# A change to a kernel

A Trainium2 kernel in Tile for eight cores. Each change is traced through the code before it is run; then its result is given, and at the end why.

## The inputs

From the reference program:

~~~python
kernel_name = 'mk_prb_d2_jaxref_r4_8b3d3a'
~~~

The reference program's inputs, by name, type and shape, before any split over the cores:

~~~text
L0_attn_x: bfloat16 [8, 1024, 256]
L0_attn_Wq: bfloat16 [256, 256]
L0_attn_Wk: bfloat16 [256, 256]
L0_attn_Wv: bfloat16 [256, 256]
L0_attn_Wo: bfloat16 [256, 256]
L0_ffn_W_gate: bfloat16 [256, 8]
L0_ffn_b_gate: bfloat16 [8]
L0_ffn_W1: bfloat16 [8, 256, 256]
L0_ffn_b1: bfloat16 [8, 256]
L0_ffn_W2: bfloat16 [8, 256, 256]
L0_ffn_b2: bfloat16 [8, 256]
L1_attn_Wq: bfloat16 [256, 256]
L1_attn_Wk: bfloat16 [256, 256]
L1_attn_Wv: bfloat16 [256, 256]
L1_attn_Wo: bfloat16 [256, 256]
L1_attn_bo: bfloat16 [256]
L1_ffn_We: bfloat16 [8, 256, 256]
L1_ffn_be: bfloat16 [8, 256]
L1_ffn_Wg: bfloat16 [256, 8]
L1_ffn_bg: bfloat16 [8]
~~~

## The kernel

This version passes the check below.

~~~python
from concourse import mybir, bass
AF = mybir.ActivationFunctionType
ALU = mybir.AluOpType
bf = mybir.dt.bfloat16
f32 = mybir.dt.float32
u32 = mybir.dt.uint32
SUM_MIN, SUM_MAX = 1e-8, 1e8
def input_shard_spec():
    return {"L0_attn_x": (("core_a", "core_b", "hbm"), None, None)}
class K:
    def __init__(self, tc, ins, out):
        self.tc, self.nc, self.ins, self.out = tc, tc.nc, ins, out
    def consts(self):
        nc, cp = self.nc, self.cp
        ident = self.ident = cp.tile([128, 128], bf, name="ident")
        nc.gpsimd.memset(ident[:], 1.0)
        nc.gpsimd.affine_select(ident[:], ident[:], pattern=[[-1, 128]], compare_op=ALU.is_equal, fill=0.0, base=0, channel_multiplier=1)
        par = cp.tile([128, 4], f32, name="par")
        self.half = cp.tile([128, 2], f32, name="half")
        nc.gpsimd.memset(par[:], 1.0)
        nc.gpsimd.affine_select(par[:], par[:], pattern=[[-32, 4]], compare_op=ALU.is_ge, fill=0.0, base=0, channel_multiplier=1)
        nc.gpsimd.affine_select(par[:], par[:], pattern=[[32, 4]], compare_op=ALU.is_ge, fill=0.0, base=15, channel_multiplier=-1)
        nc.vector.reduce_sum(self.half[:, 0:1], par[:], axis=mybir.AxisListType.X)
        nc.vector.tensor_scalar(self.half[:, 1:2], self.half[:, 0:1], -1.0, 1.0, op0=ALU.mult, op1=ALU.add)
        self.mhalf = cp.tile([128, 4], f32, name="mhalf")
        nc.gpsimd.memset(self.mhalf[:], -0.5)
        self.iota = cp.tile([128, 8], f32, name="iota")
        self.V, self.Vp = [], []
        for l in range(2):
            self.Vp.append(cp.tile([128, 8, 288], bf, name=f"V{l}"))
            self.V.append(self.Vp[l][:, :, 0:272].rearrange("p t (h d) -> p t h d", d=17))
        nc.gpsimd.memset(self.V[0][:, :, :, 16:17], 1.0)
        nc.gpsimd.memset(self.Vp[0][:, :, 272:288], 0.0)
        self.wpad = []
        for l in range(2):
            w = cp.tile([128, 4, 128], bf, name=f"wpad{l}")
            self.wpad.append(w)
    def load(self):
        nc, cp, ins = self.nc, self.cp, self.ins
        self.x = []
        xv = ins["L0_attn_x"][0].rearrange("(i p) d -> p i d", p=128)
        for g in range(2):
            self.x.append(cp.tile([128, 4, 256], bf, name=f"x{g}"))
        stage = self.ep.tile([128, 25, 256], bf, name="stage", tag="ev")
        self.raw = {}
        def attn_w(l, i, n, eng):
            t = stage[:, 8 * l + 2 * i:8 * l + 2 * i + 2, :]
            eng.dma_start(out=t, in_=ins[f"L{l}_attn_{n}"][:, :].rearrange("(a p) m -> p a m", p=128))
            self.raw[n, l] = t
        nc.sync.dma_start(out=self.x[0][:, 0:2, :], in_=xv[:, 0:2, :])
        attn_w(0, 0, "Wq", nc.scalar)
        attn_w(0, 1, "Wk", nc.sync)
        nc.scalar.dma_start(out=self.x[0][:, 2:4, :], in_=xv[:, 2:4, :])
        attn_w(0, 2, "Wv", nc.sync)
        attn_w(0, 3, "Wo", nc.scalar)
        for i, n in enumerate(("Wq", "Wk", "Wv", "Wo")):
            attn_w(1, i, n, nc.sync)
        self.Wg, self.bg = [], []
        self.brow = []
        for l in range(2):
            self.Wg.append(cp.tile([128, 2, 8], bf, name=f"Wg{l}"))
            self.bg.append(cp.tile([128, 8], bf, name=f"bg{l}"))
            self.brow.append(cp.tile([128, 256], bf, name=f"brow{l}"))
        self.b1 = cp.tile([128, 8, 2], bf, name="b1")
        self.b2 = cp.tile([8, 256], bf, name="b2")
        self.W1 = cp.tile([128, 8, 2, 256], bf, name="W1")
        self.W2 = cp.tile([128, 8, 2, 256], bf, name="W2")
        self.We = cp.tile([128, 8, 2, 256], bf, name="We")
        self.bflat = stage[:].rearrange("p s m -> p (s m)")[:, 4096:4096 + 2056]
        self.bpad = stage[:, 16:24, :].rearrange("p e (a c) -> p e a c", c=128)
        def gate_w(l, wn, bn):
            nc.sync.dma_start(out=self.Wg[l][:], in_=ins[wn][:, :].rearrange("(a p) e -> p a e", p=128))
            nc.sync.dma_start(out=self.bg[l][:], in_=ins[bn][:].partition_broadcast(128))
        def big(t, n):
            v = ins[n][:, :, :].rearrange("e (a p) h -> p e a h", p=128)
            for q in range(4):
                nc.sync.dma_start(out=t[:, 2 * q:2 * q + 2], in_=v[:, 2 * q:2 * q + 2])
        gate_w(0, "L0_ffn_W_gate", "L0_ffn_b_gate")
        nc.sync.dma_start(out=self.b1[:], in_=ins["L0_ffn_b1"][:, :].rearrange("e (a p) -> p e a", p=128))
        nc.sync.dma_start(out=self.x[1][:], in_=xv[:, 4:8, :])
        big(self.W2, "L0_ffn_W2")
        nc.sync.dma_start(out=self.b2[:], in_=ins["L0_ffn_b2"][:, :])
        big(self.W1, "L0_ffn_W1")
        gate_w(1, "L1_ffn_Wg", "L1_ffn_bg")
        big(self.We, "L1_ffn_We")
    def idle_consts(self):
        nc = self.nc
        for e in range(8):
            nc.gpsimd.memset(self.iota[:, e:e + 1], float(e))
        for l in range(2):
            nc.gpsimd.memset(self.wpad[l][:], 0.0)
            nc.gpsimd.memset(self.wpad[l][:, :, 8:9], 1.0)
            nc.gpsimd.memset(self.brow[l][:], 0.0)
        nc.gpsimd.memset(self.V[1][:, :, :, 16:17], 1.0)
        nc.gpsimd.memset(self.Vp[1][:, :, 272:288], 0.0)
        nc.gpsimd.memset(self.bflat, 0.0)
    def late_consts(self):
        nc = self.nc
        while self.slot < 1:
            yield None
        diag = self.bflat.rearrange("p (e x) -> p e x", x=257)[:, :, 0:129:128]
        nc.gpsimd.tensor_copy(diag, self.b1[:])
        self.nb1 = self.cp.tile([128, 8, 2], f32, name="nb1")
        nc.vector.tensor_scalar(self.nb1[:], self.b1[:], -1.0, None, op0=ALU.mult)
        nc.sync.dma_start(out=self.brow[1][0:8, :], in_=self.ins["L1_ffn_be"][:, :])
        nc.sync.dma_start(out=self.brow[1][8:9, :], in_=self.ins["L1_attn_bo"][:].unsqueeze(0))
        self.late = True
    def gtile(self, shape, dt, name):
        return self.gp.tile(shape, dt, name=name, tag="g")
    def transpose_weights(self, l, names):
        nc = self.nc
        ps = self.sp1.tile([128, 2, 2, 256], bf, name="wT_ps", tag="Sl")
        for j, n in enumerate(names):
            raw = self.raw[n, l]
            for mb in range(2):
                for nb in range(2):
                    nc.tensor.transpose(ps[:, j, mb, nb * 128:(nb + 1) * 128], raw[:, nb, mb * 128:(mb + 1) * 128], self.ident[:])
        for j, n in enumerate(names):
            t = self.cp.tile([128, 2, 256], bf, name=f"{n}T{l}")
            nc.scalar.copy(t[:], ps[:, j])
            self.WT[n, l] = t
    def bias_prep(self):
        nc = self.nc
        while self.slot < 2 or not self.late:
            yield None
        bp = self.bpad
        ps = self.gtile([128, 256], f32, "b2ps")
        for e in range(8):
            for hb in range(2):
                nc.tensor.matmul(ps[:], bp[:, e, hb, :], self.W2[:, e, hb, :], start=(e + hb == 0), stop=(e == 7 and hb == 1))
            if e in (1, 3, 5):
                yield 0.53, 0.0
        nc.vector.tensor_tensor(self.brow[0][0:8, :], ps[0:8, :], self.b2[:], op=ALU.add)
        yield 0.53, 0.35
    def ln_proj(self, l, h):
        nc = self.nc
        g, o = h // 2, 2 * (h % 2)
        first = l == 0 and h == 0
        while l == 1 and (0, h) not in self.fdone or l == 0 and h > 1 and self.slot < (0, 0, 3, 9)[h]:
            yield None
        src = self.x[g] if l == 0 else self.r[0, g]
        st = self.sp.tile([128, 2, 6], f32, name="st")
        mv = self.sp.tile([128, 2, 2], f32, name="mv")
        ve = self.sp.tile([128, 2], f32, name="ve")
        rs = self.sp.tile([128, 2], f32, name="rs")
        xn = self.wp.tile([128, 2, 256], bf, name="xn")
        for i in range(2):
            nc.vector.bn_stats(st[:, i, :], src[:, o + i, :])
        for i in range(2):
            nc.vector.bn_aggr(mv[:, i, :], st[:, i, :])
        nc.vector.tensor_scalar(ve[:], mv[:, :, 1], 1e-5, None, op0=ALU.add)
        nc.gpsimd.tensor_tensor(rs[:], ve[:], self.mhalf[:, 0:2], op=ALU.pow)
        yield 0.0, 0.95
        yield from self.after(1)
        for i in range(2):
            nc.vector.tensor_scalar(xn[:, i, :], src[:, o + i, :], mv[:, i, 0:1], rs[:, i:i + 1], op0=ALU.subtract, op1=ALU.mult)
        yield 0.0, 0.52
        yield from self.after(1)
        ps = self.gtile([128, 2, 256], bf, "xT_ps")
        for i in range(2):
            for c in range(2):
                nc.tensor.transpose(ps[:, c, i * 128:(i + 1) * 128], xn[:, i, c * 128:(c + 1) * 128], self.ident[:])
        if h % 2 == 0:
            self.xT[l, g] = self.xp.tile([128, 2, 512], bf, name="xT")
        xT = self.xT[l, g][:, :, o * 128:(o + 2) * 128]
        nc.vector.tensor_copy(xT, ps[:])
        self.xdone.add((l, h))
        yield 0.27, 0.35
        yield from self.after(1)
        for f in range(2):
            fs = slice(f * 128, (f + 1) * 128)
            pqk = self.gtile([128, 2, 256], f32, "pqk")
            for j, n in enumerate(("Wq", "Wk")):
                for mb in range(2):
                    nc.tensor.matmul(pqk[:, j, :], self.WT[n, l][:, mb, fs], xT[:, mb, :], start=(mb == 0), stop=(mb == 1))
            q = self.qp.tile([128, 2, 256], bf, name="q")
            k = self.kp.tile([128, 256], bf, name="k")
            if first and f == 0:
                nc.vector.tensor_scalar(q[:, 0, :], pqk[:, 0, :], self.half[:, 0:1], None, op0=ALU.mult)
                nc.scalar.activation(q[:, 1, :], pqk[:, 0, :], AF.Copy, scale=self.half[:, 1:2])
            else:
                nc.vector.tensor_tensor(q[:], pqk[:, 0, :].unsqueeze(1).to_broadcast([128, 2, 256]), self.half[:].unsqueeze(2).to_broadcast([128, 2, 256]), op=ALU.mult)
            nc.vector.tensor_copy(k[:], pqk[:, 1, :])
            self.Q[l, h, f], self.Kt[l, h, f] = q, k
            yield 0.53, 0.95
        pv = self.gtile([128, 2, 256], f32, "pv")
        for j in range(2):
            for mb in range(2):
                nc.tensor.matmul(pv[:, j, :], xT[:, mb, j * 128:(j + 1) * 128], self.WT["Wv", l][:, mb, :], start=(mb == 0), stop=(mb == 1))
        nc.vector.tensor_copy(self.V[l][:, 2 * h:2 * h + 2, :, 0:16], pv[:].rearrange("p j (h d) -> p j h d", d=16))
        self.Vdone.add((l, h))
        yield 0.53, 0.6
    def slots_of(self, l, h):
        half = [(l, h, 2, 2 * h + 1)]
        full = [[(l, h, f, kb) for kb in [2 * h, *range(2 * h)]] for f in range(2)]
        return full[0] + full[1] + half if (l, h) == (0, 0) else half + full[0] + full[1]
    def scores(self, slot):
        nc = self.nc
        l, h, f, kb = slot
        S3 = self.Sp.tile([128, 3, 512], f32, name="S")
        S1 = self.sp1.tile([128, 512], f32, name="Sl", tag="Sl")
        for j, ff in enumerate((0, 1) if f == 2 else (f,)):
            K, Q = self.Kt[l, kb // 2, ff], self.Q[l, h, ff]
            for r in range(4):
                rr = slice(32 * r, 32 * r + 32)
                dst = S3[:, r, :] if r < 3 else S1[:]
                nc.tensor.matmul(dst[:, 256 * j:256 * j + 256] if f == 2 else dst, K[rr, (kb % 2) * 128:(kb % 2 + 1) * 128],
                                 Q[rr, :, 128:256] if f == 2 else Q[rr, :, :], start=True, stop=True, tile_position=(32 * r, 0))
        return S3, S1
    def exps(self, slot, S):
        nc = self.nc
        l, h, f, kb = slot
        p3 = self.pp.tile([128, 3, 512], bf, name="P")
        p1 = self.pp.tile([128, 1, 512], bf, name="Pl")
        nc.scalar.activation(p3[:], S[0][:], AF.Exp, scale=0.25)
        nc.scalar.activation(p1[:, 0, :], S[1][:], AF.Exp, scale=0.25)
        if kb >= 2 * h:
            for p, n in ((p3, 3), (p1, 1)):
                blocks = p[:].rearrange("p r (c q) -> p r c q", q=128)
                ap = blocks if f == 2 else blocks[:, :, 0:4:2, :]
                nc.gpsimd.affine_select(ap, ap, pattern=[[0, n], [0, 4 if f == 2 else 2], [1, 128]], compare_op=ALU.is_ge, fill=0.0, base=0, channel_multiplier=-1)
        return [p3[:, r, :] for r in range(3)] + [p1[:, 0, :]]
    def pv(self, l, h, f):
        nc = self.nc
        O = self.gtile([128, 2, 8, 32], f32, "O")
        order = [2 * h + 1, 2 * h, *range(2 * h)]
        first = True
        for i, kb in enumerate(order):
            part = kb == 2 * h + 1
            key = (l, h, 2 if part else f, kb)
            while key not in self.P or self.P[key][1] >= self.slot:
                yield None
            P = self.P[key][0]
            for qi in ((1,) if part else (0, 1)):
                for hh in range(8):
                    r, par = hh // 2, hh % 2
                    col = 256 * f + 128 * par if part else 256 * par + 128 * qi
                    hd = 17 * (8 * f + hh)
                    nc.tensor.matmul(O[:, qi, hh, :], P[r][:, col:col + 128], self.Vp[l][:, kb, hd:hd + 32],
                                     start=first, stop=(kb == order[-1]), skip_group_check=True)
                    first = False
            if i % 2 and kb != order[-1]:
                yield (0.58 if i == 1 else 0.77), 0.0
        la = self.lall[:, l, h, f]
        rl = self.sp.tile([128, 2, 8], f32, name="rl")
        if f == 0:
            self.osb[l, h] = self.op.tile([128, 2, 256], bf, name="osb")
        nc.vector.tensor_scalar(la, O[:, :, :, 16], 1e-12, None, op0=ALU.max)
        nc.vector.reciprocal(rl[:], la)
        nc.vector.tensor_tensor(self.osb[l, h][:, :, f * 128:(f + 1) * 128].rearrange("p q (h d) -> p q h d", d=16),
                                O[:, :, :, 0:16], rl[:].unsqueeze(3).to_broadcast([128, 2, 8, 16]), op=ALU.mult)
        yield (0.77 if h else 0.58), 0.7
    def attention(self):
        slots = [s for l in range(2) for h in range(4) for s in self.slots_of(l, h)]
        ready = lambda s: all((s[0], s[1], f) in self.Q for f in ((0, 1) if s[2] == 2 else (s[2],)))
        last = (1, 3, 1)
        self.need(lambda: ready(slots[0]))
        S = self.scores(slots[0])
        self.need(lambda: (0, 0) in self.Vdone)
        for n, slot in enumerate(slots):
            self.slot = n
            l, h, f, kb = slot
            self.P[slot] = self.exps(slot, S), n
            if n + 1 < len(slots):
                self.need(lambda: ready(slots[n + 1]))
                S = self.scores(slots[n + 1])
            if n == 2:
                self.pvq += [((0, 0, f), self.pv(0, 0, f)) for f in range(2)]
            elif (l, h) != (0, 0):
                end = slot[:3] == last and slots[n - 1][:3] != last if slot[:3] == last else f < 2 and slots[n + 1][:3] != slot[:3]
                if end:
                    self.pvq.append(((l, h, f), self.pv(l, h, f)))
            self.fill(1.0)
        self.slot += 1
        while self.pvq:
            if self.pump() is None:
                self.step(True)
    def gate(self, l, g):
        nc = self.nc
        while (l, 2 * g + 1) not in self.xdone:
            yield None
        xT = self.xT[l, g]
        ps = self.gtile([128, 4, 8], f32, "lg_ps")
        for i in range(4):
            for mb in range(2):
                nc.tensor.matmul(ps[:, i, :], xT[:, mb, i * 128:(i + 1) * 128], self.Wg[l][:, mb, :], start=(mb == 0), stop=(mb == 1))
        lg = self.sp.tile([128, 4, 8], f32, name="lg")
        nc.vector.tensor_tensor(lg[:], ps[:], self.bg[l][:].unsqueeze(1).to_broadcast([128, 4, 8]), op=ALU.add)
        mx = self.sp.tile([128, 4, 8], f32, name="mx")
        ix = self.sp.tile([128, 4, 8], u32, name="ix")
        yield 0.2, 0.15
        for i in range(4):
            nc.vector.max(mx[:, i, :], lg[:, i, :])
            nc.vector.max_index(ix[:, i, :], mx[:, i, :], lg[:, i, :])
            if i % 2:
                yield 0.0, 0.6
        ixf = self.sp.tile([128, 4, 2], f32, name="ixf")
        nc.vector.tensor_copy(ixf[:], ix[:, :, 0:2])
        if l == 0:
            gv = mx
        else:
            gv = self.sp.tile([128, 4, 2], f32, name="gv")
            d = self.sp.tile([128, 4], f32, name="d")
            ed = self.sp.tile([128, 4], f32, name="ed")
            nc.vector.tensor_tensor(d[:], mx[:, :, 1], mx[:, :, 0], op=ALU.subtract)
            nc.scalar.activation(ed[:], d[:], AF.Exp)
            yield 0.0, 0.2
            yield from self.after(1)
            nc.vector.tensor_scalar(d[:], ed[:], 1.0, None, op0=ALU.add)
            nc.vector.reciprocal(gv[:, :, 0], d[:])
            nc.vector.tensor_tensor(gv[:, :, 1], gv[:, :, 0], ed[:], op=ALU.mult)
            yield 0.0, 0.4
        oh = self.sp.tile([128, 4, 2, 8], f32, name="oh")
        nc.vector.tensor_tensor(oh[:], self.iota[:].unsqueeze(1).unsqueeze(1).to_broadcast([128, 4, 2, 8]),
                                ixf[:].unsqueeze(3).to_broadcast([128, 4, 2, 8]), op=ALU.is_equal)
        nc.vector.tensor_tensor(oh[:], oh[:], gv[:, :, 0:2].unsqueeze(3).to_broadcast([128, 4, 2, 8]), op=ALU.mult)
        wpad = self.wpad[l]
        nc.vector.tensor_tensor(wpad[:, :, 0:8], oh[:, :, 0, :], oh[:, :, 1, :], op=ALU.add)
        yield 0.0, 0.5
        yield from self.after(1)
        pt = self.gtile([128, 4, 128], bf, "wT2_ps")
        for i in range(4):
            nc.tensor.transpose(pt[:, i, :], wpad[:, i, :], self.ident[:])
        wT = self.wp.tile([128, 512], bf, name="wT")
        nc.vector.tensor_copy(wT[:], pt[:].rearrange("p i t -> p (i t)"))
        yield 0.27, 0.35
        before = {(0, 1): (0, 0), (1, 0): (0, 1), (1, 1): (1, 0)}.get((l, g))
        while before and self.hcnt.get(before) != 8:
            yield None
        dr = self.drp.tile([8, 512], bf, name=f"wd{l}{g}")
        nc.sync.dma_start(out=dr[:, :], in_=wT[0:8, :])
        wbc = self.bp.tile([128, 8, 512], bf, name="wbc")
        nc.sync.dma_start(out=wbc[:], in_=dr[:, :].partition_broadcast(128))
        self.wT[l, g], self.wbc[l, g], self.gslot[l, g] = wT, wbc, self.slot
        yield 0.0, 0.0
    def hidden(self, l, g):
        nc = self.nc
        before = {(1, 0): (0, 0), (1, 1): (0, 1)}.get((l, g))
        while (l, g) not in self.wbc or (self.slot < self.gslot[l, g] + 4 and not self.rush) or (before and self.rows.get(before, 0) < 4):
            yield None
        xT, wbc = self.xT[l, g], self.wbc[l, g]
        hs = self.hs[l, g] = self.hp.tile([128, 8, 2, 512], bf, name="hs")
        self.hcnt[l, g] = 0
        for e in range(8):
            if l == 0:
                for hb in range(2):
                    ph = self.gtile([128, 512], f32, "ph")
                    for mb in range(2):
                        nc.tensor.matmul(ph[:], self.W1[:, e, mb, hb * 128:(hb + 1) * 128], xT[:, mb, :], start=(mb == 0), stop=(mb == 1))
                    nc.vector.scalar_tensor_tensor(hs[:, e, hb, :], ph[:], self.nb1[:, e, hb:hb + 1], wbc[:, e, :], op0=ALU.max, op1=ALU.mult)
                    yield 0.53, 0.66
            else:
                nc.vector.tensor_tensor(hs[:, e], xT[:], wbc[:, e, :].unsqueeze(1).to_broadcast([128, 2, 512]), op=ALU.mult)
                yield 0.0, 0.6
            self.hcnt[l, g] = e + 1
    def moe(self, l, g):
        nc = self.nc
        while self.hcnt.get((l, g), 0) < (8 if l == 0 else 6):
            yield None
        hs, wT = self.hs[l, g], self.wT[l, g]
        W = self.W2 if l == 0 else self.We
        src = self.x[g] if l == 0 else self.r[0, g]
        r = self.r[l, g] = self.rp.tile([128, 4, 256], f32, name="r")
        for i in range(4):
            ts = slice(i * 128, (i + 1) * 128)
            py = self.gtile([128, 256], f32, "py")
            nc.tensor.matmul(py[:], wT[:, ts], self.brow[l][:], start=True, stop=False)
            for e in range(8):
                while self.hcnt[l, g] <= e:
                    yield None
                for hb in range(2):
                    nc.tensor.matmul(py[:], hs[:, e, hb, ts], W[:, e, hb, :], start=False, stop=(e == 7 and hb == 1))
                if e % 2 and e < 7:
                    yield 0.55, 0.0
            nc.vector.tensor_tensor(r[:, i, :], py[:], src[:, i, :], op=ALU.add)
            self.rows[l, g] = i + 1
            yield 0.55, 0.35
    def fin(self, l, h):
        nc = self.nc
        g, o = h // 2, 2 * (h % 2)
        while self.rows.get((l, g), 0) < o + 2:
            yield None
        yield from self.after(1)
        osb, r = self.osb[l, h], self.r[l, g]
        pt = self.gtile([128, 2, 2, 128], bf, "oT_ps")
        for c in range(2):
            for j in range(2):
                nc.tensor.transpose(pt[:, j, c, :], osb[:, j, c * 128:(c + 1) * 128], self.ident[:])
        oT = self.wp.tile([128, 2, 2, 128], bf, name="oT")
        nc.vector.tensor_copy(oT[:], pt[:])
        yield 0.27, 0.35
        yield from self.after(1)
        po = self.gtile([128, 2, 256], f32, "po")
        for j in range(2):
            for c in range(2):
                nc.tensor.matmul(po[:, j, :], oT[:, j, c, :], self.WT["Wo", l][:, c, :], start=(c == 0), stop=(c == 1))
        if l == 0:
            dst = r[:, o:o + 2, :]
        else:
            self.ob[h] = self.obp.tile([128, 514], bf, name="ob")
            dst = self.ob[h][:, 0:512].rearrange("p (i d) -> p i d", d=256)
            if h == 3 and self.guard:
                self.range_flag(self.ob[h][:, 512:514])
        nc.vector.tensor_tensor(dst, po[:], r[:, o:o + 2, :], op=ALU.add)
        self.fdone.add((l, h))
        yield 0.27, 0.6
        if l == 1:
            self.share(h)
            self.shared.add(h)
            yield 0.0, 0.0
    def range_flag(self, dst):
        nc = self.nc
        la = self.lall[:].rearrange("p l h f q e -> p (l h f q e)")
        ext = self.cp.tile([128, 2], f32, name="ext")
        bad = self.cp.tile([128, 2], f32, name="bad")
        nc.vector.tensor_reduce(ext[:, 0:1], la, axis=mybir.AxisListType.X, op=ALU.max)
        nc.vector.tensor_reduce(ext[:, 1:2], la, axis=mybir.AxisListType.X, op=ALU.min)
        nc.vector.tensor_scalar(bad[:, 0:1], ext[:, 0:1], SUM_MAX, None, op0=ALU.is_gt)
        nc.vector.tensor_scalar(bad[:, 1:2], ext[:, 1:2], SUM_MIN, None, op0=ALU.is_lt)
        nc.vector.tensor_copy(dst, bad[:])
    def any_flag(self, ev):
        nc = self.nc
        fl = self.cp.tile([128, 1], f32, name="fl")
        flb = self.cp.tile([128, 1], bf, name="flb")
        ones = self.cp.tile([128, 1], bf, name="ones")
        cnt = self.cp.tile([1, 1], mybir.dt.int32, name="cnt")
        nc.vector.memset(ones[:], 1.0)
        nc.vector.tensor_reduce(fl[:], ev[:, :, 512:514], axis=mybir.AxisListType.XY, op=ALU.max)
        nc.vector.tensor_copy(flb[:], fl[:])
        ps = self.gtile([1, 1], f32, "flag_ps")
        nc.tensor.matmul(ps[:], flb[:], ones[:], start=True, stop=True)
        nc.vector.tensor_copy(cnt[:], ps[:])
        return nc.values_load(cnt[0:1, 0:1], min_val=0, max_val=128)
    def share(self, h):
        tc, nc = self.tc, self.nc
        w = 514 if h == 3 and self.guard else 512
        ev = self.ep.tile([128, 8, w], bf, name="ev", tag="ev")
        with tc.collective(replica_groups=[list(range(8))], shared_outs=[ev[:]], sems=1) as cc:
            inc = cc.remote_dma_broadcast_einops(ev[:], self.ob[h][:, 0:w], remote_sem=cc.sems[0], repeat="R p c -> S p R c")
            cc.wait_inc(cc.sems[0], inc, acquire=[ev[:]])
        for i in range(2):
            t = 256 * h + 128 * i
            (nc.sync, nc.scalar)[i].dma_start(out=self.out[:, t:t + 128, :].rearrange("r p d -> p r d"), in_=ev[:, :, 256 * i:256 * i + 256])
        self.ev = ev
    def max_attention(self, l, h):
        nc = self.nc
        osb = self.osb[l, h] = self.op.tile([128, 2, 256], bf, name="osb")
        for qi in range(2):
            nk = 2 * h + qi + 1
            for f in range(2):
                O = self.gtile([128, 8, 32], f32, "O")
                first = True
                for hh in range(8):
                    r, par = hh // 2, hh % 2
                    rr = slice(32 * r, 32 * r + 32)
                    S = self.Sp.tile([128, 1024], f32, name="Sq")
                    for c in range(0, nk, 2):
                        w = min(256, 128 * (nk - c))
                        nc.tensor.matmul(S[:, 128 * c:128 * c + w], self.Q[l, h, f][rr, par, 128 * qi:128 * qi + 128],
                                         self.Kt[l, c // 2, f][rr, 0:w], start=True, stop=True, tile_position=(32 * r, 0))
                    n = 128 * nk
                    s = self.fp.tile([128, 1024], f32, name="s")
                    nc.vector.tensor_copy(s[:, 0:n], S[:, 0:n])
                    nc.gpsimd.affine_select(s[:, n - 128:n], s[:, n - 128:n], pattern=[[-1, 128]], compare_op=ALU.is_ge, fill=-1e30, base=0, channel_multiplier=1)
                    m = self.sp.tile([128, 1], f32, name="m")
                    nm = self.sp.tile([128, 1], f32, name="nm")
                    nc.vector.reduce_max(m[:], s[:, 0:n], axis=mybir.AxisListType.X)
                    nc.vector.tensor_scalar(nm[:], m[:], -0.25, None, op0=ALU.mult)
                    p = self.fp.tile([128, 1024], bf, name="p")
                    nc.scalar.activation(p[:, 0:n], s[:, 0:n], AF.Exp, bias=nm[:], scale=0.25)
                    pt = self.Tp.tile([128, 8, 128], bf, name="pt")
                    for kb in range(nk):
                        nc.tensor.transpose(pt[:, kb, :], p[:, 128 * kb:128 * kb + 128], self.ident[:])
                    pT = self.fp.tile([128, 8, 128], bf, name="pT")
                    nc.vector.tensor_copy(pT[:, 0:nk], pt[:, 0:nk])
                    hd = 17 * (8 * f + hh)
                    for kb in range(nk):
                        nc.tensor.matmul(O[:, hh, :], pT[:, kb, :], self.Vp[l][:, kb, hd:hd + 32], start=first, stop=(kb == nk - 1), skip_group_check=True)
                        first = False
                la = self.sp.tile([128, 8], f32, name="la")
                nc.vector.tensor_scalar(la[:], O[:, :, 16], 1e-12, None, op0=ALU.max)
                nc.vector.reciprocal(la[:], la[:])
                nc.vector.tensor_tensor(osb[:, qi, f * 128:(f + 1) * 128].rearrange("p (h d) -> p h d", d=16),
                                        O[:, :, 0:16], la[:].unsqueeze(2).to_broadcast([128, 8, 16]), op=ALU.mult)
    def recompute(self):
        def drain(gen):
            for _ in gen:
                pass
        self.rush, self.slot = True, 10 ** 6
        self.fresh()
        for l in range(2):
            for h in range(4):
                drain(self.ln_proj(l, h))
            for h in range(4):
                self.max_attention(l, h)
            for g in range(2):
                drain(self.gate(l, g))
                drain(self.hidden(l, g))
                drain(self.moe(l, g))
            for h in range(4):
                drain(self.fin(l, h))
    def add(self, name, gen, bulk=False):
        q = self.queues[bulk]
        later = [i for i, (n, _) in enumerate(q) if n[0] == "h"] if not bulk and name[0] != "h" else []
        q.insert(later[0] if later else len(q), (name, gen))
    def after(self, n):
        s = self.slot + (n if self.slot > 3 else 0)
        while self.slot < s and not self.rush:
            yield None
    def step(self, bulk, urgent=False):
        q = self.queues[bulk]
        for item in list(q):
            if urgent and item[0][0] == "h":
                continue
            c = next(item[1], -1)
            if c == -1:
                q.remove(item)
                print("filler", item[0], "done at", self.slot)
            elif c is not None:
                return c
            elif bulk:
                return None
    def pump(self):
        while self.pvq:
            key, gen = self.pvq[0]
            self.need(lambda: (key[0], key[1]) in self.Vdone)
            c = next(gen, -1)
            if c != -1:
                return c
            self.pvq.pop(0)
            if key[2] == 1:
                self.done(*key[:2])
    def beside(self):
        while self.side:
            c = next(self.side[0], -1)
            if c != -1:
                return c
            self.side.pop(0)
    def fill(self, w):
        pe = self.pe = min(self.pe, 0.4) + (self.pe_rate if self.slot < 48 else 1.6) * w
        dve = self.dve = min(self.dve, 0.4) + self.dve_rate * w
        kinds = [lambda: self.step(False), self.pump, lambda: self.step(True)]
        for _ in range(2):
            c = self.beside()
            if c:
                self.dve -= c[1]
        idle = 0
        k = 0
        while self.pe > 0.2 and self.dve > 0.2 and idle < 3:
            c = kinds[k % 3]()
            k += 1
            if c is None:
                idle += 1
                continue
            idle = 0
            self.pe -= c[0]
            self.dve -= c[1]
    def need(self, ready):
        if not ready(): print("FORCED", self.slot, [n for n, _ in self.queues[0]], [n for n, _ in self.queues[1]])
        stuck = 0
        while not ready():
            self.rush = self.step(False, True) is None
            if self.rush:
                self.beside()
                if self.step(True) is None:
                    self.pump()
                stuck += 1
                assert stuck < 200
        self.rush = False
    def fresh(self):
        self.xT, self.Q, self.Kt = {}, {}, {}
        self.hcnt, self.gslot, self.hs, self.P, self.rows = {}, {}, {}, {}, {}
        self.Vdone, self.shared, self.fdone, self.xdone = set(), set(), set(), set()
        self.osb, self.wT, self.wbc, self.r, self.ob = {}, {}, {}, {}, {}
    def run(self):
        from contextlib import ExitStack
        tc, nc = self.tc, self.nc
        def pools(es, **bufs):
            for n, b in bufs.items():
                setattr(self, n, es.enter_context(tc.sbuf_pool(name=n, bufs=b)))
            self.drp = es.enter_context(tc.tile_pool(name="dr", bufs=1, space=bass.MemoryType.DRAM))
        with tc.sbuf_pool(name="const", bufs=1) as self.cp:
            with ExitStack() as es:
                pools(es, sp=4, wp=3, xp=3, qp=6, kp=12, pp=10, op=5, bp=1, hp=2, rp=3, ep=2, obp=2)
                self.Sp = es.enter_context(tc.psum_pool(name="S", bufs=1))
                self.sp1 = es.enter_context(tc.psum_pool(name="Sl", bufs=2))
                self.gp = es.enter_context(tc.psum_pool(name="g", bufs=3))
                self.WT = {}
                self.fresh()
                self.rush = self.late = False
                self.pe, self.dve, self.pe_rate, self.dve_rate = 0, 0, 1.8, 2.0
                self.queues, self.side, self.pvq, self.slot, self.guard = ([], []), [], [], 0, True
                self.load()
                with tc.high_priority():
                    self.consts()
                self.lall = self.cp.tile([128, 2, 4, 2, 2, 8], f32, name="lall")
                with tc.manual_schedule(engines={mybir.EngineType.PE, mybir.EngineType.DVE, mybir.EngineType.Pool}):
                    self.main()
                flags = self.any_flag(self.ev)
            with tc.If(flags > 0):
                with ExitStack() as es:
                    pools(es, sp=2, wp=2, xp=2, qp=16, kp=16, fp=2, op=4, bp=1, hp=1, rp=4, ep=1, obp=2)
                    self.Sp = es.enter_context(tc.psum_pool(name="S", bufs=2))
                    self.Tp = es.enter_context(tc.psum_pool(name="T", bufs=1))
                    self.gp = es.enter_context(tc.psum_pool(name="g", bufs=2))
                    self.guard = False
                    self.recompute()
    def done(self, l, h):
        self.add(f"f{l}{h}", self.fin(l, h))
        if l == 0:
            self.add(f"p1{h}", self.ln_proj(1, h))
            if h % 2:
                self.add(f"g1{h // 2}", self.gate(1, h // 2))
                self.side.append(self.hidden(1, h // 2))
    def main(self):
        self.transpose_weights(0, ("Wq", "Wk"))
        for h in range(2):
            p = self.ln_proj(0, h)
            next(p)
            self.add(f"p0{h}", p)
        p00, p01 = (p for _, p in self.queues[0])
        self.transpose_weights(0, ("Wv", "Wo"))
        next(p00)
        next(p00)
        next(p01)
        self.transpose_weights(1, ("Wq", "Wk"))
        next(p00)
        next(p01)
        self.transpose_weights(1, ("Wv", "Wo"))
        self.idle_consts()
        self.add("g00", self.gate(0, 0))
        self.add("late", self.late_consts())
        self.add("p02", self.ln_proj(0, 2))
        self.add("p03", self.ln_proj(0, 3))
        self.add("g01", self.gate(0, 1))
        self.add("bias", self.bias_prep(), bulk=True)
        for l in range(2):
            for g in range(2):
                if l == 0:
                    self.add(f"h{l}{g}", self.hidden(l, g), bulk=True)
                self.add(f"m{l}{g}", self.moe(l, g), bulk=True)
        self.attention()
        self.need(lambda: 3 in self.shared)
def kernel(tc, ins, outs):
    K(tc, ins, outs[0]).run()
~~~

## The check

Each version is built for the chip and then run in the instruction-level simulator with its race detector on. The run must end, and the outputs must be finite and agree with the reference within bounds. A version can fail by a data race, a semaphore race, a deadlock, NaN or inf, wrong values, a read of memory that it has not written, or a refusal by the build. The simulator fills memory that was never written with NaN and refuses most reads of bytes that still belong to an earlier tile. Tile gives a tile its slot at its first write; tiles of one tag take their slots in the order in which the code first writes them, while other ready work may be reordered; a deadlock over slots is found when the kernel is built.

## Change 1, to the kernel above

~~~diff
--- before.py
+++ after.py
@@ -275,33 +275,34 @@
         while self.pvq:
             if self.pump() is None:
                 self.step(True)
-    def gate(self, l, g):
-        nc = self.nc
-        while (l, 2 * g + 1) not in self.xdone:
+    def gate(self, l, g, i0=0, i1=4):
+        nc = self.nc
+        n = i1 - i0
+        while (l, 2 * g + i1 // 2 - 1) not in self.xdone:
             yield None
         xT = self.xT[l, g]
-        ps = self.gtile([128, 4, 8], f32, "lg_ps")
-        for i in range(4):
+        ps = self.gtile([128, n, 8], f32, "lg_ps")
+        for i in range(n):
             for mb in range(2):
-                nc.tensor.matmul(ps[:, i, :], xT[:, mb, i * 128:(i + 1) * 128], self.Wg[l][:, mb, :], start=(mb == 0), stop=(mb == 1))
-        lg = self.sp.tile([128, 4, 8], f32, name="lg")
-        nc.vector.tensor_tensor(lg[:], ps[:], self.bg[l][:].unsqueeze(1).to_broadcast([128, 4, 8]), op=ALU.add)
-        mx = self.sp.tile([128, 4, 8], f32, name="mx")
-        ix = self.sp.tile([128, 4, 8], u32, name="ix")
+                nc.tensor.matmul(ps[:, i, :], xT[:, mb, (i0 + i) * 128:(i0 + i + 1) * 128], self.Wg[l][:, mb, :], start=(mb == 0), stop=(mb == 1))
+        lg = self.sp.tile([128, n, 8], f32, name="lg")
+        nc.vector.tensor_tensor(lg[:], ps[:], self.bg[l][:].unsqueeze(1).to_broadcast([128, n, 8]), op=ALU.add)
+        mx = self.sp.tile([128, n, 8], f32, name="mx")
+        ix = self.sp.tile([128, n, 8], u32, name="ix")
         yield 0.2, 0.15
-        for i in range(4):
+        for i in range(n):
             nc.vector.max(mx[:, i, :], lg[:, i, :])
             nc.vector.max_index(ix[:, i, :], mx[:, i, :], lg[:, i, :])
             if i % 2:
                 yield 0.0, 0.6
-        ixf = self.sp.tile([128, 4, 2], f32, name="ixf")
+        ixf = self.sp.tile([128, n, 2], f32, name="ixf")
         nc.vector.tensor_copy(ixf[:], ix[:, :, 0:2])
         if l == 0:
             gv = mx
         else:
-            gv = self.sp.tile([128, 4, 2], f32, name="gv")
-            d = self.sp.tile([128, 4], f32, name="d")
-            ed = self.sp.tile([128, 4], f32, name="ed")
+            gv = self.sp.tile([128, n, 2], f32, name="gv")
+            d = self.sp.tile([128, n], f32, name="d")
+            ed = self.sp.tile([128, n], f32, name="ed")
             nc.vector.tensor_tensor(d[:], mx[:, :, 1], mx[:, :, 0], op=ALU.subtract)
             nc.scalar.activation(ed[:], d[:], AF.Exp)
             yield 0.0, 0.2
@@ -310,37 +311,42 @@
             nc.vector.reciprocal(gv[:, :, 0], d[:])
             nc.vector.tensor_tensor(gv[:, :, 1], gv[:, :, 0], ed[:], op=ALU.mult)
             yield 0.0, 0.4
-        oh = self.sp.tile([128, 4, 2, 8], f32, name="oh")
-        nc.vector.tensor_tensor(oh[:], self.iota[:].unsqueeze(1).unsqueeze(1).to_broadcast([128, 4, 2, 8]),
-                                ixf[:].unsqueeze(3).to_broadcast([128, 4, 2, 8]), op=ALU.is_equal)
-        nc.vector.tensor_tensor(oh[:], oh[:], gv[:, :, 0:2].unsqueeze(3).to_broadcast([128, 4, 2, 8]), op=ALU.mult)
+        oh = self.sp.tile([128, n, 2, 8], f32, name="oh")
+        nc.vector.tensor_tensor(oh[:], self.iota[:].unsqueeze(1).unsqueeze(1).to_broadcast([128, n, 2, 8]),
+                                ixf[:].unsqueeze(3).to_broadcast([128, n, 2, 8]), op=ALU.is_equal)
+        nc.vector.tensor_tensor(oh[:], oh[:], gv[:, :, 0:2].unsqueeze(3).to_broadcast([128, n, 2, 8]), op=ALU.mult)
         wpad = self.wpad[l]
-        nc.vector.tensor_tensor(wpad[:, :, 0:8], oh[:, :, 0, :], oh[:, :, 1, :], op=ALU.add)
+        nc.vector.tensor_tensor(wpad[:, i0:i1, 0:8], oh[:, :, 0, :], oh[:, :, 1, :], op=ALU.add)
         yield 0.0, 0.5
         yield from self.after(1)
-        pt = self.gtile([128, 4, 128], bf, "wT2_ps")
-        for i in range(4):
-            nc.tensor.transpose(pt[:, i, :], wpad[:, i, :], self.ident[:])
-        wT = self.wp.tile([128, 512], bf, name="wT")
-        nc.vector.tensor_copy(wT[:], pt[:].rearrange("p i t -> p (i t)"))
+        pt = self.gtile([128, n, 128], bf, "wT2_ps")
+        for i in range(n):
+            nc.tensor.transpose(pt[:, i, :], wpad[:, i0 + i, :], self.ident[:])
+        if i0 == 0:
+            self.wT[l, g] = self.wp.tile([128, 512], bf, name="wT")
+        ts = slice(i0 * 128, i1 * 128)
+        wT = self.wT[l, g]
+        nc.vector.tensor_copy(wT[:, ts], pt[:].rearrange("p i t -> p (i t)"))
         yield 0.27, 0.35
         before = {(0, 1): (0, 0), (1, 0): (0, 1), (1, 1): (1, 0)}.get((l, g))
-        while before and self.hcnt.get(before) != 8:
-            yield None
-        dr = self.drp.tile([8, 512], bf, name=f"wd{l}{g}")
-        nc.sync.dma_start(out=dr[:, :], in_=wT[0:8, :])
-        wbc = self.bp.tile([128, 8, 512], bf, name="wbc")
-        nc.sync.dma_start(out=wbc[:], in_=dr[:, :].partition_broadcast(128))
-        self.wT[l, g], self.wbc[l, g], self.gslot[l, g] = wT, wbc, self.slot
+        while i0 == 0 and before and self.hcnt.get((*before, 1)) != 8:
+            yield None
+        dr = self.drp.tile([8, n * 128], bf, name=f"wd{l}{g}{i0}")
+        nc.sync.dma_start(out=dr[:, :], in_=wT[0:8, ts])
+        if i0 == 0:
+            self.wbc[l, g] = self.bp.tile([128, 8, 512], bf, name="wbc")
+        nc.sync.dma_start(out=self.wbc[l, g][:, :, ts], in_=dr[:, :].partition_broadcast(128))
+        self.gslot[l, g, i0] = self.slot
         yield 0.0, 0.0
-    def hidden(self, l, g):
+    def hidden(self, l, g, i0=0, i1=4):
         nc = self.nc
         before = {(1, 0): (0, 0), (1, 1): (0, 1)}.get((l, g))
-        while (l, g) not in self.wbc or (self.slot < self.gslot[l, g] + 4 and not self.rush) or (before and self.rows.get(before, 0) < 4):
+        while (l, g, i0) not in self.gslot or (self.slot < self.gslot[l, g, i0] + 4 and not self.rush) or (before and i0 == 0 and self.rows.get(before, 0) < 4):
             yield None
         xT, wbc = self.xT[l, g], self.wbc[l, g]
-        hs = self.hs[l, g] = self.hp.tile([128, 8, 2, 512], bf, name="hs")
-        self.hcnt[l, g] = 0
+        if i0 == 0:
+            self.hs[l, g] = self.hp.tile([128, 8, 2, 512], bf, name="hs")
+        hs, ts = self.hs[l, g], slice(i0 * 128, i1 * 128)
         for e in range(8):
             if l == 0:
                 for hb in range(2):
@@ -350,12 +356,13 @@
                     nc.vector.scalar_tensor_tensor(hs[:, e, hb, :], ph[:], self.nb1[:, e, hb:hb + 1], wbc[:, e, :], op0=ALU.max, op1=ALU.mult)
                     yield 0.53, 0.66
             else:
-                nc.vector.tensor_tensor(hs[:, e], xT[:], wbc[:, e, :].unsqueeze(1).to_broadcast([128, 2, 512]), op=ALU.mult)
-                yield 0.0, 0.6
-            self.hcnt[l, g] = e + 1
+                nc.vector.tensor_tensor(hs[:, e, :, ts], xT[:, :, ts], wbc[:, e, ts].unsqueeze(1).to_broadcast([128, 2, (i1 - i0) * 128]), op=ALU.mult)
+                yield 0.0, 0.15 * (i1 - i0)
+            for i in range(i0, i1, 2):
+                self.hcnt[l, g, i // 2] = e + 1
     def moe(self, l, g):
         nc = self.nc
-        while self.hcnt.get((l, g), 0) < (8 if l == 0 else 6):
+        while self.hcnt.get((l, g, 0), 0) < (8 if l == 0 else 4):
             yield None
         hs, wT = self.hs[l, g], self.wT[l, g]
         W = self.W2 if l == 0 else self.We
@@ -363,10 +370,12 @@
         r = self.r[l, g] = self.rp.tile([128, 4, 256], f32, name="r")
         for i in range(4):
             ts = slice(i * 128, (i + 1) * 128)
+            while self.hcnt.get((l, g, i // 2), 0) < 4:
+                yield None
             py = self.gtile([128, 256], f32, "py")
             nc.tensor.matmul(py[:], wT[:, ts], self.brow[l][:], start=True, stop=False)
             for e in range(8):
-                while self.hcnt[l, g] <= e:
+                while self.hcnt[l, g, i // 2] <= e:
                     yield None
                 for hb in range(2):
                     nc.tensor.matmul(py[:], hs[:, e, hb, ts], W[:, e, hb, :], start=False, stop=(e == 7 and hb == 1))
@@ -401,7 +410,11 @@
             dst = self.ob[h][:, 0:512].rearrange("p (i d) -> p i d", d=256)
             if h == 3 and self.guard:
                 self.range_flag(self.ob[h][:, 512:514])
-        nc.vector.tensor_tensor(dst, po[:], r[:, o:o + 2, :], op=ALU.add)
+        if l == 1 and h == 3:
+            for j in range(2):
+                nc.vector.tensor_tensor(dst[:, j], po[:, j, :], r[:, o + j, :], op=ALU.add)
+        else:
+            nc.vector.tensor_tensor(dst, po[:], r[:, o:o + 2, :], op=ALU.add)
         self.fdone.add((l, h))
         yield 0.27, 0.6
         if l == 1:
@@ -425,7 +438,7 @@
         ones = self.cp.tile([128, 1], bf, name="ones")
         cnt = self.cp.tile([1, 1], mybir.dt.int32, name="cnt")
         nc.vector.memset(ones[:], 1.0)
-        nc.vector.tensor_reduce(fl[:], ev[:, :, 512:514], axis=mybir.AxisListType.XY, op=ALU.max)
+        nc.vector.tensor_reduce(fl[:], ev[:, :, 256:258], axis=mybir.AxisListType.XY, op=ALU.max)
         nc.vector.tensor_copy(flb[:], fl[:])
         ps = self.gtile([1, 1], f32, "flag_ps")
         nc.tensor.matmul(ps[:], flb[:], ones[:], start=True, stop=True)
@@ -433,15 +446,19 @@
         return nc.values_load(cnt[0:1, 0:1], min_val=0, max_val=128)
     def share(self, h):
         tc, nc = self.tc, self.nc
-        w = 514 if h == 3 and self.guard else 512
-        ev = self.ep.tile([128, 8, w], bf, name="ev", tag="ev")
-        with tc.collective(replica_groups=[list(range(8))], shared_outs=[ev[:]], sems=1) as cc:
-            inc = cc.remote_dma_broadcast_einops(ev[:], self.ob[h][:, 0:w], remote_sem=cc.sems[0], repeat="R p c -> S p R c")
-            cc.wait_inc(cc.sems[0], inc, acquire=[ev[:]])
+        end = 514 if h == 3 and self.guard else 512
+        cuts = (0, 256, end) if h == 3 else (0, end)
+        ev = [self.ep.tile([128, 8, b - a], bf, name=f"ev{a}", tag="ev") for a, b in zip(cuts, cuts[1:])]
+        with tc.collective(replica_groups=[list(range(8))], shared_outs=[e[:] for e in ev], sems=len(ev)) as cc:
+            incs = [cc.remote_dma_broadcast_einops(e[:], self.ob[h][:, a:a + e.shape[2]], remote_sem=sem, repeat="R p c -> S p R c")
+                    for e, a, sem in zip(ev, cuts, cc.sems)]
+            for e, sem, inc in zip(ev, cc.sems, incs):
+                cc.wait_inc(sem, inc, acquire=[e[:]])
         for i in range(2):
             t = 256 * h + 128 * i
-            (nc.sync, nc.scalar)[i].dma_start(out=self.out[:, t:t + 128, :].rearrange("r p d -> p r d"), in_=ev[:, :, 256 * i:256 * i + 256])
-        self.ev = ev
+            src = ev[i][:, :, 0:256] if h == 3 else ev[0][:, :, 256 * i:256 * i + 256]
+            (nc.sync, nc.scalar)[i].dma_start(out=self.out[:, t:t + 128, :].rearrange("r p d -> p r d"), in_=src)
+        self.ev = ev[-1]
     def max_attention(self, l, h):
         nc = self.nc
         osb = self.osb[l, h] = self.op.tile([128, 2, 256], bf, name="osb")
@@ -540,7 +557,7 @@
         pe = self.pe = min(self.pe, 0.4) + (self.pe_rate if self.slot < 48 else 1.6) * w
         dve = self.dve = min(self.dve, 0.4) + self.dve_rate * w
         kinds = [lambda: self.step(False), self.pump, lambda: self.step(True)]
-        for _ in range(2):
+        for _ in range(3):
             c = self.beside()
             if c:
                 self.dve -= c[1]
@@ -599,7 +616,7 @@
                 flags = self.any_flag(self.ev)
             with tc.If(flags > 0):
                 with ExitStack() as es:
-                    pools(es, sp=2, wp=2, xp=2, qp=16, kp=16, fp=2, op=4, bp=1, hp=1, rp=4, ep=1, obp=2)
+                    pools(es, sp=2, wp=2, xp=2, qp=16, kp=16, fp=2, op=4, bp=1, hp=1, rp=4, ep=2, obp=2)
                     self.Sp = es.enter_context(tc.psum_pool(name="S", bufs=2))
                     self.Tp = es.enter_context(tc.psum_pool(name="T", bufs=1))
                     self.gp = es.enter_context(tc.psum_pool(name="g", bufs=2))
@@ -608,10 +625,10 @@
     def done(self, l, h):
         self.add(f"f{l}{h}", self.fin(l, h))
         if l == 0:
+            part = (1, h // 2, 2 * (h % 2), 2 * (h % 2) + 2)
+            self.add(f"g1{h}", self.gate(*part))
             self.add(f"p1{h}", self.ln_proj(1, h))
-            if h % 2:
-                self.add(f"g1{h // 2}", self.gate(1, h // 2))
-                self.side.append(self.hidden(1, h // 2))
+            self.side.append(self.hidden(*part))
     def main(self):
         self.transpose_weights(0, ("Wq", "Wk"))
         for h in range(2):
~~~

### Trace

1. Inventory, in diff order.
 - `gate` takes `i0, i1`; the tag-`g` PSUM tiles, the `sp` tiles, the `wpad` rows, the `wT` columns, `dr` and the `wbc` columns are cut to a part. `gslot` is keyed `(l, g, i0)`.
 - `hidden` takes the same part; `hcnt` is keyed by half.
 - `moe` waits per half.
 - `fin(1, 3)` adds in two instructions.
 - `any_flag` reads columns 256:258.
 - `share(3)` has two `ev` tiles and two semaphores.
 - `fill` calls `beside` three times.
 - The recompute `ep` goes from 1 to 2.
 - `done` queues a gate and a hidden per h.

2. Gate shapes. For (1,0,0,2): n=2, and the wait is `(1, 0)` in `xdone`. For (1,0,2,4) it is `(1, 1)`. For (0,g,0,4) it is `(0, 2g+1)`, as before. The matmul reads `xT[:, mb, (i0 + i) * 128:...]`: columns 0:256 for the first part, which `ln_proj(1, 0)` copies before `xdone.add`, and 256:512 for the second, from `ln_proj(1, 1)`. Unwritten columns are not read. `lg_ps` shrinks to 64 bytes per partition, `wT2_ps` to 512; each fits one bank.

3. Is every half of `wT` written before a read? Part 0 makes the tile and writes 0:256; part 2 writes 256:512. The first DMA reads only `wT[0:8, ts]`. `moe` reads `wT[:, ts]` for i=0,1 after `hcnt[l,g,0]` reaches 4, and for i=2,3 after `hcnt[l,g,1]` reaches 4; each hidden part follows its own gate's `gslot`. So each half is written first.

4. `wbc`, `bufs=1`. `gate(1,0,0,2)` waits until `hcnt[(0,1,1)] == 8`. A layer-0 hidden runs `range(0, 4, 2)` and sets both halves, so that key reaches 8. `gate(1,1,0,2)` waits on `hcnt[(1,0,1)]`, set by the second hidden part. `self.side` is served from its head, so part 0 has finished by then. All readers of the old `wbc` are issued before the new first write, hence no slot cycle.

5. Can `gate(1,0,2,4)` reach `self.wbc[l, g]` before part 0 makes it? Its before-wait is switched off by `while i0 == 0 and before`, and `step(False)` passes over a blocked generator. Part 0 can sit blocked while h01 runs, so the order rests on pacing. Part 2 needs fin(0,1), which needs `rows[0,0] == 4`, close to the end of m00; h01 starts then and has 16 yields. The other chain is fin (two `after(1)`), ln_proj (two before `xdone`), and the gate (two more): at least about six slots. The same non-bulk queue also serves the rest of p10 and g10 first. Those are some 18 or more small steps against 16 bulk steps, and `fill` gives bulk the turns in which the others are blocked. The counts are close, and the printed lines do not guarantee the order. If it broke, the build would stop on a missing key. This stays open as a possible H.

6. The same question for (1,1): part 0 waits for hidden(1,0,2,4), which starts four slots after its gate and then runs at up to three steps a slot. Part 2 needs fin(0,3), which needs all 16 steps of m01 after h01. That leaves far more room.

7. `hidden(1, g, ...)`: `hs[:, e, :, ts]`, `xT[:, :, ts]` and the broadcast `wbc` are all [128,2,256]; all are bf16 in SBUF on VectorE, legal. The `hs` tile is made by part 0 behind `rows.get(before, 0) < 4`, so layer 0's readers precede reuse with `hp=2`. Part 2 follows it in `side`, so `self.hs[l, g]` exists.

8. `moe`: for l=1, i=0 the loop waits on half 0 and i=2 on half 1; `while self.hcnt[l, g, i // 2] <= e` keeps e in step, with the key present after the count of 4. For l=0 both halves move together and start at 8. The accumulation order in `py` is unchanged, and each `py` has its own tile.

9. `fin(1,3)`: `dst[:, j]`, `po[:, j, :]` and `r[:, o + j, :]` are [128,256]. One input is PSUM and one SBUF, which meets the Trainium skill's limit of one PSUM tensor input per VectorE instruction. The two adds write disjoint columns 0:256 and 256:512; the flag fills 512:514.

10. `share(3)`: cuts are (0,256,514), so the tiles are 256 and 258 wide. The sources are `ob[:, 0:256]` and `ob[:, 256:514]`, all written. Flag columns 512:514 land at 256:258 of the second tile, which `any_flag` reads. With `ep=2` both tiles need both slots; the earlier `ev` tiles are released once their output DMAs finish, and nothing in those DMAs needs the new tiles. Each broadcast has its own semaphore and wait, so neither count can be met by the other's increments. How the collective orders peers' readiness is not printed, but both tiles are in `shared_outs`.

11. Recompute: `guard` is False, so the cuts are (0,256,512), and `ep=2` fits both. Default parts give `gslot[l,g,0]`; `rush` skips the slot test, and `hcnt[(0,1,1)]` is 8 when gate(1,0) asks. The extra `ep` slot costs 8192 bytes beside roughly 160 KB, well under the roughly 208 KiB the Trainium skill gives as usable.

12. Other pools: the `sp` tags keep 4 buffers with at most two or three gates interleaved, and `d` and `ed` are read within their own gate. `wT` still makes four tiles over three buffers, the fourth after m00. `dr` names now include `i0`.

13. Final `need`: side steps for layer 1 rise from 16 to 32, each `stuck` round running one `beside`; this stays below 200.

14. Ranking: the only open fault is step 5's host-side ordering, possible but not shown. The riskiest access is part 2's write into `self.wbc[l, g][:, :, ts]`; `self.wbc[l, g] = self.bp.tile(...)` in part 0 must come first, which the queue order and pacing favour. All data accesses close, so a pass is forecast, with a build stop as the alternative.

Verdict before the run: it passes the check (chance of passing: 66 in 100).

### Result

The version passed the check.

## Why change 1 passed

A near version deadlocked:

~~~text
concourse.bass_interp.DeadlockException: Deadlock detected!
Tile ev0_11606 (needed by I-11608, InstRemoteDMABroadcastHostgenTriggerAnt from kernel.py::443) is waiting for a slot of tag 'ev' of pool 'ep' (bufs=1).
Core 0, ins I-11610, InstRemoteDMABroadcastHostgenTriggerAnt from kernel.py::444 deadlocked waiting for instruction I-11608, InstRemoteDMABroadcastHostgenTriggerAnt from kernel.py::443 to complete in instruction I-11610
Core 0, ins I-11611, InstRemoteDMABroadcastHostgenTriggerAnt from kernel.py::444 deadlocked waiting for instruction I-11608, InstRemoteDMABroadcastHostgenTriggerAnt from kernel.py::443 to complete in instruction I-11611
[cut]
~~~

From that version to this one (the hunks that bear on the fault; 6 others are left out):

~~~diff
--- before.py
+++ after.py
@@ -608,5 +617,5 @@
             with tc.If(flags > 0):
                 with ExitStack() as es:
-                    pools(es, sp=2, wp=2, xp=2, qp=16, kp=16, fp=2, op=4, bp=1, hp=1, rp=4, ep=1, obp=2)
+                    pools(es, sp=2, wp=2, xp=2, qp=16, kp=16, fp=2, op=4, bp=1, hp=1, rp=4, ep=2, obp=2)
                     self.Sp = es.enter_context(tc.psum_pool(name="S", bufs=2))
                     self.Tp = es.enter_context(tc.psum_pool(name="T", bufs=1))
~~~

It could most easily have broken in the recompute arm. `recompute` calls `fin(1, 3)`, hence `share(3)`. With `guard` False, `cuts = (0, 256, end)` gives two 256-wide tiles, both `tag="ev"` and both in one collective. Both tiles are in that collective's `shared_outs`, and the broadcasts into them come before the output DMAs, so neither tile can be freed by its DMA before the other needs a slot. `ep=2` in the second `pools(...)` call gives each tile one.

The near version has `ep=1` there. Its message names `tag 'ev' of pool 'ep' (bufs=1)`; the main phase already had `ep=2`, so the pool is the recompute one. I-11608 waits for ev0's slot, and I-11610 and I-11611 wait for I-11608. Likely these are triggers of the two-tile `share(3)`; the message does not show which tile held the slot.

The rule, from the code and message: tiles of one tag that must live together need that many slots. The build makes the arm even if `flags > 0` never holds at run time, and a deadlock found there gives no program.

The split gate also holds. Part 0 makes `self.wbc[l, g]` before part 2 writes its columns, and `while i0 == 0 and before` keeps the new `wbc` behind the old one's readers.

On a chip. No chip run of this version is shown, and a pass in the simulator leaves that open.

The trace in hindsight. The forecast was right. Steps 10 and 11 decided it: the first sees that both tiles need both slots, the second that the recompute's `ep=2` fits them and the space allows it.

Recounted: 64 and 512 bytes in step 2, 16 steps in steps 5 and 6, 8192 bytes in step 11, and 16 to 32 side steps in step 13.

Step 5's doubt is settled: the build hit no missing `self.wbc[l, g]` key, so part 0 came first. Steps 5 and 6 rested on pacing estimates, and step 13 did not count its rounds. Step 10 left the peers' readiness open as unprinted; the run met no fault there.

To carry over. When one transfer is cut into several tiles of one tag inside one collective, check the buffer count of that tag in every pool set that the code is built with, including a rarely taken `tc.If` arm.
